# A change to a kernel

A Trainium2 kernel in raw Bass. Each change is traced through the code before it is run; then its result is given, and at the end why.

## The inputs

From the reference program:

~~~python
kernel_name = 'mk_prb_d4_jaxref_r8_e63c30'
~~~

The reference program's inputs, by name, type and shape:

~~~text
L0_attn_x: float32 [4, 1024, 128]
L0_attn_W: float32 [128, 128]
L0_attn_bias: float32 [128]
L0_ffn_W_r: float32 [128, 128]
L0_ffn_W_k: float32 [128, 128]
L0_ffn_W_v: float32 [128, 128]
L0_ffn_mu_r: float32 [128]
L0_ffn_mu_k: float32 [128]
L1_attn_qkv: float32 [128, 3, 16, 64]
L1_attn_out_w: float32 [16, 64, 128]
L1_attn_rpe_bias: float32 [16, 256]
L1_ffn_gate_w: float32 [128, 8]
L1_ffn_gate_b: float32 [8]
L1_ffn_w1: float32 [8, 128, 512]
L1_ffn_b1: float32 [8, 512]
L1_ffn_w2: float32 [8, 512, 128]
L1_ffn_b2: float32 [8, 128]
L1_ffn_ln_g: float32 [128]
L1_ffn_ln_b: float32 [128]
L2_attn_Wq: float32 [128, 128]
L2_attn_Wk: float32 [128, 128]
L2_attn_Wv: float32 [128, 128]
L2_attn_Wo: float32 [128, 128]
L2_ffn_router_w: float32 [128, 8]
L2_ffn_router_b: float32 [8]
L2_ffn_w1: float32 [8, 128, 512]
L2_ffn_b1: float32 [8, 512]
L2_ffn_w2: float32 [8, 512, 128]
L2_ffn_b2: float32 [8, 128]
L2_ffn_ow1: float32 [128, 512]
L2_ffn_ob1: float32 [512]
L2_ffn_ow2: float32 [512, 128]
L2_ffn_ob2: float32 [128]
L3_attn_conv_w: float32 [128, 1, 3]
L3_attn_maa_x: float32 [128]
L3_attn_maa_w: float32 [128]
L3_attn_maa_k: float32 [128]
L3_attn_maa_v: float32 [128]
L3_attn_maa_r: float32 [128]
L3_attn_maa_g: float32 [128]
L3_attn_maa_w1: float32 [128, 160]
L3_attn_maa_w2: float32 [5, 32, 128]
L3_attn_time_decay: float32 [128]
L3_attn_decay_w1: float32 [128, 64]
L3_attn_decay_w2: float32 [64, 128]
L3_attn_Wr: float32 [128, 128]
L3_attn_Wk: float32 [128, 128]
L3_attn_Wv: float32 [128, 128]
L3_attn_Wg: float32 [128, 128]
L3_attn_Wo: float32 [128, 128]
L3_attn_ln_w: float32 [128]
L3_attn_ln_b: float32 [128]
L3_attn_gate_w: float32 [128, 128]
L3_attn_gate_b: float32 [128]
L3_ffn_W_r: float32 [128, 128]
L3_ffn_W_k: float32 [128, 128]
L3_ffn_W_v: float32 [128, 128]
L3_ffn_mu_r: float32 [128]
L3_ffn_mu_k: float32 [128]
~~~

## The kernel

This version passes the check below. Parts that the changes do not touch are left out, as marked.

~~~python
import concourse.bass as bass
from concourse import mybir
from contextlib import ExitStack
import numpy as np
F32 = mybir.dt.float32
BF16 = mybir.dt.bfloat16
U32 = mybir.dt.uint32
I32 = mybir.dt.int32
ALU = mybir.AluOpType
ACT = mybir.ActivationFunctionType
AX = mybir.AxisListType
P = 128
B, T = 4, 1024
N = B * T
NT = N // P
TT = T // P
CH = 512
CT = CH // P
TP = T + 2
LN_EPS = 1e-5
class Phase:
    def __init__(self, nc, tag):
        self.nc, self.tag, self.ctx, self.sems = nc, tag, ExitStack(), []
    def sb(self, name, shape, dt=F32):
        return self.ctx.enter_context(self.nc.sbuf_tensor(f"{self.tag}_{name}", shape, dt))
    def ps(self, name, shape=(P, CH), dt=F32):
        return self.ctx.enter_context(self.nc.psum_tensor(f"{self.tag}_{name}", list(shape), dt))
    def sem(self, name):
        s = self.nc.alloc_semaphore(f"{self.tag}_{name}")
        self.sems.append(s)
        return s
    def end(self):
        self.nc.clear_and_free_semaphores(self.sems)
        self.nc.all_engine_barrier()
        self.ctx.close()
def load_columns(sp, sem, dst, src, lo=0, hi=None):
# ... lines 37 to 42 left out
    ph = Phase(nc, "init")
    loaded, made = ph.sem("loaded"), ph.sem("made")
    small_in, blank, scanned, filled, cut = (ph.sem(n) for n in ("smallin", "blank", "scanned", "filled", "cut"))
# ... lines 46 to 55 left out
        def _(sp):
            lo, n = rpe
            sp.dma_start(G["WA"][0:H, lo:lo + n + 1], wts[0][0:H, lo:lo + n + 1]).then_inc(small_in, 16)
            sp.dma_start(G["X"][:, :, :], G["x_dram"].rearrange("(n p) d -> p n d", p=P)).then_inc(loaded, 16)
            n = 16 + load_columns(sp, loaded, G["WA"], wts[0], 0, first)
            sp.wait_ge(loaded, n)
# ... lines 62 to 84 left out
            dve.tensor_tensor_scan(t1[:, K:K + S], G["WA"][0:H, rpe[0]:rpe[0] + S], zero[:, 0:S], 0.0, ALU.add,
                                   ALU.add).then_inc(scanned, 1)
            dve.tensor_scalar(t2, dist, G["WA"][0:H, slopes[0]:slopes[0] + 1], None, ALU.mult).then_inc(cut, 1)
# ... lines 88 to 106 left out
def layernorm(nc, G, tag, loads=None):
    ph = Phase(nc, tag)
    X, XNT = G["X"], G["XNT"]
    stats = ph.sb("stats", [P, NT, 6])
    mean, half, sq, m2, var, sd, rstd = (ph.sb(n, [P, NT]) for n in ("mean", "half", "sq", "m2", "var", "sd", "rstd"))
    XR = G["XR"]
    H = NT // 2
    NB = 4
    pst = [ph.ps(f"t{i}") for i in range(NB)]
    stats_done, mv_done, sd_done, rstd_done = (ph.sem(n) for n in ("stats", "mv", "sd", "rstd"))
    xn_dve, tr_done, out_done = (ph.sem(n) for n in ("xndve", "tr", "out"))
    def scale(engine, n):
# ... lines 119 to 122 left out
            def _(sp):
                loads(sp)
# ... lines 125 to 163 left out
        def _(act):
            def deviation(h):
                cut = slice(h * H, (h + 1) * H)
                act.wait_ge(mv_done, h + 1)
                act.activation(sd[:, cut], var[:, cut], ACT.Sqrt, bias=G["eps"][:, 0:1], scale=0.25).then_inc(sd_done, 1)
            deviation(0)
            for c in range(NT // CT):
                b, h = divmod(c, TT // CT)
                if c == H // CT:
                    deviation(1)
                act.wait_ge(tr_done, c + 1)
                act.copy(XNT[:, b, 1 + h * CH:1 + (h + 1) * CH], pst[c % NB][:, :]).then_inc(out_done, 1)
        @block.tensor
        def _(pe):
            for c in range(NT // CT):
                pe.wait_ge(xn_dve, c + 1)
                if c >= NB:
                    pe.wait_ge(out_done, c - NB + 1)
                for k in range(CT):
                    ins = pe.transpose(pst[c % NB][:, k * P:(k + 1) * P], XR[:, c * CT + k, :], G["ident"][:, :])
                ins.then_inc(tr_done, 1)
    ph.end()
def channel_mix(nc, G, tag, wr, wk, wv, mu_r, mu_k, attn=None):
    ph = Phase(nc, tag)
    X, XNT = G["X"], G["XNT"]
# ... lines 189 to 199 left out
    dx_done, mixed, rk_done, sig_done, relu_done, k2_done, v_done, prod_done, delta_done, tr_done, x_done, wc_psum, wc_done = (
        ph.sem(n) for n in names)
    def tokens(c, by):
        return XNT[:, c // 2, by + c % 2 * CH:by + (c % 2 + 1) * CH]
    with nc.Block() as block:
        @block.vector
        def _(dve):
# ... lines 207 to 227 left out
            def add(c):
                dve.wait_ge(tr_done, c + 1)
                rows = X[:, c * CT:(c + 1) * CT, :]
                dve.tensor_tensor(rows, rows, pst[c % NV][:, :].rearrange("p (k d) -> p k d", k=CT), ALU.add).then_inc(x_done, 1)
# ... lines 232 to 246 left out
        def _(act):
            for c in range(NC):
                s = c % 2
                act.wait_ge(rk_done, c + 1)
                act.activation(kr[:, s, :], psk[s][:, :], ACT.Relu).then_inc(relu_done, 1)
                if c >= 2:
                    act.wait_ge(v_done, c - 1)
                act.wait_ge(relu_done, c + 1)
                act.activation(k2[:, s, :], kr[:, s, :], ACT.Square).then_inc(k2_done, 1)
                if c >= 2:
                    act.wait_ge(delta_done, c - 1)
                act.activation(sig[:, s, :], psr[s][:, :], ACT.Sigmoid).then_inc(sig_done, 1)
        @block.tensor
        def _(pe):
# ... lines 261 to 272 left out
            def second(c):
# ... lines 274 to 277 left out
                pe.matmul(psv[c % NV][:, :], wv, k2[:, s, :], start=True, stop=True).then_inc(v_done, 1)
            def turn(c):
                s = c % 2
                pe.wait_ge(delta_done, c + 1)
                if c >= NV:
                    pe.wait_ge(x_done, c - NV + 1)
# ... lines 284 to 292 left out
            for c in range(NC):
                second(c)
                if c:
                    turn(c - 1)
                if c + 2 < NC:
# ... lines 298 to 304 stand in the diff
    D = P // HG
    first_trip, end_trip = trips
    TRIPS = end_trip - first_trip
    NG = 2 * TRIPS
    IT = NG * B
    U = HG * TT
    K = P - 1
    chunks = [(i, c, u) for i in range(TT) for c in range(i // CT + 1) for u in range(HG)]
    turns = [(i, u, c) for i in range(TT) for u in range(HG) for c in range(i // CT + 1)]
    R = len(chunks)
    chunk_at = {key: k for k, key in enumerate(chunks)}
    turn_at = {key: k for k, key in enumerate(turns)}
    HALF = R // 2
    NB = 4
    wq, wk, wv, wo = ph.sb("wq", [P, P]), ph.sb("wk", [P, P]), ph.sb("wv", [P, P]), ph.sb("wo", [P, P])
# ... lines 320 to 324 left out
    V = [w2[:, s * T:(s + 1) * T].rearrange("p (j d) -> p j d", j=TT) for s in range(2)]
    mU = [w2[:, (2 + s) * T:(3 + s) * T] for s in range(2)]
    nmax, first_max = ph.sb("nmax", [P, U]), ph.sb("firstmax", [P, U])
    rsum, rinv = ph.sb("rsum", [P, U]), ph.sb("rinv", [P, U])
    pS = [ph.ps(f"S{i}") for i in range(NB)]
    pT = [ph.ps(f"T{i}") for i in range(2)]
    pO = ph.ps("O")
    pP = ph.ps("P")
    zeroed, w_ok, wv_ok, wo_ok = (ph.sem(n) for n in ("zeroed", "wok", "wvok", "wook"))
# ... lines 334 to 340 stand in the diff
    PROJECT = {0: 0, 1: 1, 2: 2, 3: 3, 6: 4, 7: 5}
    OUT = {4: 0, 5: 1}
    def length(i):
        return (i + 1) * P
    def span(i, c):
        return c * CH, min((c + 1) * CH, length(i))
    def soft(i, u):
# ... lines 348 to 364 stand in the diff
            def load(g, s):
                for u in range(HG):
                    src = bass.AP(tab.tensor, ((g + 2 * first_trip) * HG + u) * (K + T), [[1, P], [1, T]])
                    sp.dma_start(tb[:, s, u, :], src).then_inc(tb_in[s], 16)
# ... lines 369 to 388 stand in the diff
                                       ALU.mult).then_inc(n_sb, 1)
            pool.memset(wo[:, :], 0.0)
            pool.memset(mU[1], 0.0).then_inc(zeroed, 1)
            g0 = 2 * first_trip
            pool.tensor_copy(wq[:, :], wq_all[:, g0 * P:(g0 + 1) * P])
# ... lines 394 to 417 stand in the diff
                kind, half = divmod(job, 2)
                if kind < 2:
                    pe.matmul(pP[:, :], (wq, wk)[kind][:, :], XNT[:, b, 1 + half * CH:1 + (half + 1) * CH],
                              start=True, stop=True).then_inc((q_ps, k_ps)[kind], 1)
                else:
                    for t in range(CT):
                        i = half * CT + t
                        ins = pe.matmul(pP[:, t * P:(t + 1) * P], XNT[:, b, 1 + i * P:1 + (i + 1) * P], wv[:, :],
                                        start=True, stop=True)
                    ins.then_inc(v_ps, 1)
            def evacuated(it, job):
                if job == 0:
                    pe.wait_ge(v_sb, it * 2 + 2)
# ... lines 431 to 434 left out
                elif job == 4:
                    pe.wait_ge(x_sb, it * 2 + 2)
                else:
                    pe.wait_ge(v_sb, it * 2 + 3)
            def output(it, s, j):
                if j == 0:
                    pe.wait_ge(o_sb, it * 2 + 1)
                else:
                    pe.wait_ge(x_sb, it * 2 + 1)
                for t in range(CT):
                    ins = pe.matmul(pP[:, t * P:(t + 1) * P], mU[1 - s][:, (j * CT + t) * P:(j * CT + t + 1) * P], wo[:, :],
                                    start=True, stop=True)
# ... lines 447 to 453 stand in the diff
                    pe.wait_ge(k_sb, at * 2 + 2)
                lo, hi = span(i0, c)
                for u in range(HG):
                    k = chunk_at[i0, c, u]
                    half = slice(u * D, (u + 1) * D)
                    pe.wait_ge(s_sb, at * R + k + 1)
                    pe.matmul(pS[k % NB][:, 0:hi - lo], Qf[half, b0 % 2, i0 * P:(i0 + 1) * P], Kf[half, b0 % 2, lo:hi],
                              start=True, stop=True).then_inc(s_ps, 1)
            def turn(it, i, u):
                pe.wait_ge(n_sb, it * U + i * HG + u + 1)
                for c in range(i // CT + 1):
                    k = turn_at[i, u, c]
                    pe.wait_ge((t_sb_a, t_sb_d)[k % 2], it * HALF + k // 2 + 1)
                    lo, hi = span(i, c)
# ... lines 468 to 471 left out
            def values(it, s, i):
# ... lines 473 to 475 left out
                if i == 0:
                    pe.wait_ge(v_sb, it * 2 + 2)
                if i in (0, CT):
                    pe.wait_ge(o_sb, it * 2 + i // CT + 1)
                for j in range(i + 1):
                    for u in range(HG):
                        half = slice(u * D, (u + 1) * D)
# ... lines 483 to 496 stand in the diff
                            pe.wait_ge(wv_ok, g + 2)
# ... lines 498 to 505 stand in the diff
                    turn(it, i, 1)
                    for c in range(2):
                        scores(it, b, i + LEAD, c)
                    if i >= 1:
                        values(it, s, i - 1)
                values(it, s, TT - 1)
            pe.wait_ge(zeroed, 1)
            pe.wait_ge(w_ok, 1)
            pe.wait_ge(wv_ok, 1)
            for job in range(6):
                if job in (1, 2):
                    pe.wait_ge(q_sb, job)
                elif job in (3, 4):
                    pe.wait_ge(k_sb, job - 2)
                elif job == 5:
                    pe.wait_ge(v_sb, 1)
# ... lines 522 to 529 stand in the diff
        def _(act):
            def project_v(p, s, half):
                act.wait_ge(v_ps, 2 * p + half + 1)
                act.copy(V[s][:, half * CT:(half + 1) * CT, :], pP[:, :].rearrange("p (k d) -> p k d", k=CT))\
                   .then_inc(v_sb, 1)
            def project_k(p, s, half):
                act.wait_ge(k_ps, 2 * p + half + 1)
# ... lines 537 to 542 stand in the diff
                    act.activation(soft(i0, u), soft(i0, u), ACT.Exp, bias=nmax[:, n:n + 1], scale=-1.0,
                                   accum_out=rsum[:, n:n + 1]).then_inc(p_sb, 1)
            def copies(it, i, u):
                for c in range(i // CT + 1):
                    k = turn_at[i, u, c]
                    if k % 2 == 0:
                        lo, hi = span(i, c)
                        act.wait_ge(t_ps, it * R + k + 1)
                        act.copy(PT[:, i % 2 * HG + u, lo:hi], pT[0][:, 0:hi - lo]).then_inc(t_sb_a, 1)
# ... lines 552 to 570 stand in the diff
            for half in range(2):
                project_k(0, 0, half)
            for half in range(2):
# ... lines 574 to 605 stand in the diff
                                             scalar=start, op0=ALU.add, op1=ALU.min, accum_out=peak).then_inc(s_sb, 1)
            def copies(it, i, u):
                for c in range(i // CT + 1):
                    k = turn_at[i, u, c]
                    if k % 2:
                        lo, hi = span(i, c)
                        dve.wait_ge(t_ps, it * R + k + 1)
# ... lines 613 to 618 stand in the diff
                dve.wait_ge(y_ps, it * 2 + j + 1)
# ... lines 620 to 646 stand in the diff
def alibi_attention(nc, G, V9, qstack, kstack, w1, w2, ybuf, R):
    ph = Phase(nc, "a2")
    HU = V9.shape[2]
    IT = V9.shape[1]
# ... lines 651 to 653 left out
    ROW = (slice(0, SR), slice(64, 64 + SR))
    NS = 3
    mix = G["XR"][:, :, :].rearrange("p a b -> p (a b)").rearrange("p (i t c) -> p i t c", i=IT, t=TT)
# ... lines 657 to 677 left out
    LEAD = 6
# ... lines 679 to 681 left out
    zeroed, consts, cleared = ph.sem("zeroed"), ph.sem("consts"), ph.sem("cleared")
    stack_in = [ph.sem(f"stackin{s}") for s in range(NS)]
    mrow_in = [ph.sem(f"mrowin{s}") for s in range(NS)]
    ring_in, ring_out, m_part, m_row = (ph.sem(n) for n in ("ringin", "ringout", "mpart", "mrow"))
    e_ps, e_sb, weighed, o_sb, r_inv = (ph.sem(n) for n in ("eps", "esb", "weighed", "osb", "rinvs"))
    def ahead(it, n):
        at, k = (it + 2, n - LEAD) if n >= LEAD else (it + 1, n + LEAD)
# ... lines 689 to 700 left out
    for it in range(IT):
# ... lines 702 to 712 left out
    with nc.Block() as block:
# ... lines 714 to 740 left out
        def _(sp):
            def load(it):
                s, h = it % NS, it * HU
                for half in range(2):
                    for dst, src in ((QS, qstack), (KS, kstack)):
                        sp.dma_start(dst[s][ROW[half], :, :], bass.AP(src.tensor, (h + half) * SR * T,
                                                                      [[T, SR], [2 * SR * T, HW], [1, T]]))\
                          .then_inc(stack_in[s], 16)
# ... lines 749 to 930 left out
    ph = Phase(nc, "a2o")
    X = G["X"]
    mix = G["XR"][:, :, :].rearrange("p a b -> p (a b)").rearrange("p (i t c) -> p i t c", i=4 * B, t=TT)
    rows = ph.sb("rows", [P, 2, CT, 4, 32])
# ... lines 935 to 962 left out
        def _(act):
            for c in range(chunks):
                act.wait_ge(t_ps, c + 1)
                if c >= 2:
                    act.wait_ge(y_ps, c - 1)
                act.copy(mT[:, c % 2, :], pT[c % 2][:, :]).then_inc(t_sb, 1)
        @block.vector
        def _(dve):
            def gather(c):
                b, h = divmod(c, TT // CT)
                if c >= 2:
                    dve.wait_ge(t_ps, c - 1)
                dve.tensor_copy(rows[:, c % 2, :, :, :].rearrange("p t g d -> p g t d"),
                                mix[:, 4 * b:4 * b + 4, h * CT:(h + 1) * CT, :]).then_inc(r_sb, 1)
            gather(0)
            dve.wait_ge(R["gathered"], 16 * NT)
            for c in range(chunks):
                if c + 1 < chunks:
                    gather(c + 1)
                dve.wait_ge(y_ps, c + 1)
                xv = X[:, c * CT:(c + 1) * CT, :]
                dve.tensor_tensor(xv, xv, pY[c % 2][:, :].rearrange("p (k d) -> p k d", k=CT), ALU.add).then_inc(y_sb, 1)
    ph.end()
def moe_route(nc, G, gw, gb, R):
    ph = Phase(nc, "f1r")
    XNT, XR = G["XNT"], G["XR"]
    E, W, TL = 8, R["width"], R["tiles"]
    slot, eid, sel, share = R["slot"], R["eid"], R["sel"], R["share"]
    wide = [P, NT, E]
# ... lines 992 to 1001 left out
    part = ph.sb("part", [P, 1])
# ... lines 1003 to 1007 left out
        ph.sem(n) for n in ("const", "own", "biassb", "biasps", "lgps", "bothsb", "cntps", "difsb", "exsb"))
    ends_sb, ends_ps, past_sb, eid_ps, rows_out = (
        ph.sem(n) for n in ("endssb", "endsps", "pastsb", "eidps", "rowsout"))
# ... lines 1011 to 1013 left out
        def _(sp):
            sp.dma_start(R["rows"].rearrange("(n p) d -> p n d", p=P), XR[:, :, :]).then_inc(rows_out, 16)
            sp.wait_ge(const, 1)
            for k in range(TL // 8):
                sp.dma_start(R["slots"][k * 8 * P:(k + 1) * 8 * P, :].rearrange("(p n) d -> p (n d)", p=P), zrows[:, :])\
                  .then_inc(rows_out, 16)
            sp.wait_ge(rows_out, 16 * (1 + TL // 8))
        @block.gpsimd
        def _(pool):
            pool.memset(zrows[:, :], 0.0).then_inc(const, 1)
            pool.iota(io[:, :, :], [[0, NT], [1, E]], base=0, channel_multiplier=0,
                      allow_small_or_imprecise_dtypes=True).then_inc(const, 1)
            pool.iota(steps[:, :, :], [[0, E], [P, NT]], base=0, channel_multiplier=0,
                      allow_small_or_imprecise_dtypes=True).then_inc(const, 1)
            pool.iota(tile_io[:, :], [[1, TL]], base=0, channel_multiplier=0,
                      allow_small_or_imprecise_dtypes=True).then_inc(const, 1)
            pool.memset(zero[:, :], 0.0).then_inc(const, 1)
            pool.memset(part[:, :], 1.0 / P).then_inc(const, 1)
# ... lines 1032 to 1050 left out
        def _(act):
            act.wait_ge(dif_sb, 1)
            act.activation(ex[:, :], dif[:, :], ACT.Exp).then_inc(ex_sb, 1)
# ... lines 1054 to 1114 left out
def moe_tiles(nc, G, w12, b2, R):
    ph = Phase(nc, "f1t")
    FC, NW = 4, 3
# ... lines 1118 to 1122 left out
    spread, bias = ph.sb("spread", [P, 8 * P]), ph.sb("bias", [P, NW, P])
# ... lines 1124 to 1129 left out
    BL = TL // 8
    rows_in = [ph.sem(f"rowsin{k}") for k in range(BL)]
    rows_out = [ph.sem(f"rowsout{k}") for k in range(2)]
    w_ok, b_ok, x_ps, x_sb, up, gelu, down, sum_sb, y_sb, spread_ps, spread_sb = (
        ph.sem(n) for n in ("wok", "bok", "xps", "xsb", "up", "gelu", "down", "sumsb", "ysb", "spreadps", "spreadsb"))
    with nc.Block() as block:
        @block.sync
        def _(sp):
            for n in range(3):
                sp.wait_ge(R["sent"][n], 16 * len(range(n, 2 * NT, 3)))
            for k in range(BL):
                sp.dma_start(xs[:, k * 8:(k + 1) * 8, :], slots[k * 8 * P:(k + 1) * 8 * P, :].rearrange("(t p) d -> p t d", p=P))\
                  .then_inc(rows_in[k], 16)
            for k in range(BL):
                sp.wait_ge(y_sb, (k + 1) * 8)
                sp.dma_start(outs[k * 8 * P:(k + 1) * 8 * P, :].rearrange("(t p) d -> p t d", p=P), ys[:, k % 2, :, :])\
                  .then_inc(rows_out[k % 2], 16)
            for k in range(2):
                sp.wait_ge(rows_out[k], 16 * len(range(k, BL, 2)))
        @block.gpsimd
        def _(pool):
            for t in range(TL):
                e = pool.value_load(eid[0:1, t:t + 1], min_val=0, max_val=7)
                if t >= NW:
                    pool.wait_ge(down, t - NW + 1)
                pool.tensor_copy(wb[:, t % NW, :], w12[:, bass.ds(e * EW, EW)]).then_inc(w_ok, 1)
                if t == 0:
                    pool.wait_ge(spread_sb, 2)
                if t >= NW:
                    pool.wait_ge(sum_sb, t - NW + 1)
                pool.tensor_copy(bias[:, t % NW, :], spread[:, bass.ds(e * P, P)]).then_inc(b_ok, 1)
# ... lines 1161 to 1201 left out
        def _(act):
            for half in range(2):
                act.wait_ge(spread_ps, half + 1)
                act.copy(spread[:, half * CH:(half + 1) * CH], pU[half][:, :]).then_inc(spread_sb, 1)
            for t in range(TL):
                if t >= 2:
                    act.wait_ge(down, t - 1)
                act.wait_ge(up, t + 1)
                for f in range(FC):
                    act.activation(h[:, t % 2, f, :], pU[t % 2][:, f * P:(f + 1) * P], ACT.Gelu,
                                   bias=wb[:, t % NW, FC * P + f:FC * P + f + 1]).then_inc(gelu, 1)
        @block.vector
        def _(dve):
            def inputs(t):
# ... lines 1216 to 1218 left out
                dve.tensor_copy(xT[:, t % 3, :], pX[t % 2][:, :]).then_inc(x_sb, 1)
            def outputs(t):
# ... lines 1221 to 1226 left out
                dve.tensor_tensor(y, pY[t % 2][:, :], bias[:, t % NW, :], ALU.add).then_inc(sum_sb, 1)
# ... lines 1228 to 1236 left out
def routing(nc, G, layer):
    W, TL = P + 1, 2 * NT + 8
    def sb(name, shape, dt):
        return layer.enter_context(nc.sbuf_tensor("f1" + name, shape, dt))
    R = dict(width=W, tiles=TL, slot=sb("slot", [P, 2, NT], U32), eid=sb("eid", [1, TL], I32), sel=sb("sel", [8, TL], F32))
    R["ring"] = G["WA"][:, 0:3 * W].rearrange("p (n w) -> p n w", n=3)
    R["share"] = G["WA"][:, 3 * W:3 * W + 2 * NT].rearrange("p (c n) -> p c n", c=2)
    R["rows"] = nc.dram_tensor("f1_rows", [N, P], F32).ap()
    R["slots"] = nc.dram_tensor("f1_slots", [TL * P, W], F32).ap()
    R["outs"] = nc.dram_tensor("f1_outs", [TL * P, P], F32).ap()
    R["marked"], R["gathered"], R["joined"] = (nc.alloc_semaphore("f1_" + n) for n in ("marked", "gathered", "joined"))
    R["ring_in"] = [nc.alloc_semaphore(f"f1_ringin{n}") for n in range(3)]
    R["sent"] = [nc.alloc_semaphore(f"f1_sent{n}") for n in range(3)]
    return R
def dispatch(R):
    ring, ring_in, sent = R["ring"], R["ring_in"], R["sent"]
    def fetch(sp):
        for k in range(2 * NT):
            if k >= 3:
                sp.wait_ge(sent[k % 3], 16 * (k // 3))
            sp.dma_start(ring[:, k % 3, 0:P], R["rows"][k % NT * P:(k % NT + 1) * P, :]).then_inc(ring_in[k % 3], 16)
    def scatter(pool, k):
        c, t = divmod(k, NT)
        pool.wait_ge(ring_in[k % 3], 16 * (k // 3 + 1))
        pool.tensor_copy(ring[:, k % 3, P:P + 1], R["share"][:, c, t:t + 1]).then_inc(R["marked"], 1)
        pool.wait_ge(R["marked"], k + 1)
# ... lines 1263 to 1271 stand in the diff
        if c == 0:
            pool.indirect_dma_start(out=R["acc"][:, t, :], out_offset=None, in_=R["outs"][:, :], in_offset=place)\
                .then_inc(R["gathered"], 16)
        else:
            if t == 0:
                pool.wait_ge(R["gathered"], 16 * NT)
# ... lines 1278 to 1345 stand in the diff
    E, FC, CAP = 8, 4, 160
    SL = E * CAP
    ST = SL // P
    NC = NT // CT
    used = [0]
    def carve(n):
        lo, used[0] = used[0], used[0] + n
        return G["WA"][:, lo:lo + n]
    yr = carve(SL).rearrange("p (t d) -> p t d", t=ST)
# ... lines 1355 to 1361 left out
    wide = [P, NT, E]
# ... lines 1363 to 1367 left out
        ph.sb(n, [P, NT]) for n in ("eid", "rank", "valid", "inval", "spare", "slot", "scf", "gaf", "tmp"))
# ... lines 1369 to 1374 left out
    pR = ph.ps("R")
    const, zeroed, scattered, loaded, ob_in = (ph.sem(n) for n in ("const", "zeroed", "scattered", "loaded", "obin"))
    bias_sb, bias_ps, lg_ps, own, one_hot, cnt_ps, slots_done = (
        ph.sem(n) for n in ("biassb", "biasps", "lgps", "own", "onehot", "cntps", "slots"))
    o_up, o_relu, o_down, o_sum, o_add = (ph.sem(n) for n in ("oup", "orelu", "odown", "osum", "oadd"))
    v_ps, v_sb, j_ps, j_high, j_rest, j_mid, j_low = (
        ph.sem(n) for n in ("vps", "vsb", "jps", "jhigh", "jrest", "jmid", "jlow"))
    parts_out = [ph.sem(f"partsout{n}") for n in range(NP)]
    bt_ps, bt_sb, up, act_up, dve_up, down, act_down, yt_ps, yt_sb = (
        ph.sem(n) for n in ("btps", "btsb", "up", "actup", "dveup", "down", "actdown", "ytps", "ytsb"))
    SR = qstack.shape[1]
    PAIRS = ((0, 0), (0, 1), (0, 2), (1, 0), (1, 1), (2, 0))
# ... lines 1387 to 1393 left out
    with nc.Block() as block:
        @block.sync
        def _(sp):
            sp.dma_start(ob2, bass.AP(rows.tensor, 2 * P, [[0, P], [1, P]])).then_inc(ob_in, 16)
# ... lines 1398 to 1410 left out
            for n, group in enumerate(groups):
                sp.wait_ge(yt_sb, n + 1)
                lo, hi = group[0], group[-1] + 1
                sp.dma_start(ybuf[lo * P:hi * P, :].rearrange("(t p) d -> p t d", p=P), yr[:, lo:hi, :]).then_inc(R["stored"], 16)
# ... lines 1415 to 1435 left out
        def _(pe):
# ... lines 1437 to 1527 left out
            def turn(n):
                group = groups[n]
# ... lines 1530 to 1696 left out
def wkv(nc, G, tag, w, mixer, spare, out):
    ph = Phase(nc, tag)
    X, XNT = G["X"], G["XNT"]
# ... lines 1700 to 1703 left out
    def tile(name, pair=False):
# ... lines 1705 to 1707 left out
    r, k, dec, g, gate, xv = (tile(n, True) for n in ("r", "k", "dec", "g", "gate", "xv"))
    ca, dx, x5, t5a, xw, xk, xr, xg = (tile(n) for n in ("ca", "dx", "x5", "t5a", "xw", "xk", "xr", "xg"))
    yg, yc, sq, rs = (tile(n) for n in ("yg", "yc", "sq", "rs"))
# ... lines 1711 to 1714 left out
    eps, centre, less = ph.sb("geps", [P, 1]), ph.sb("centre", [P, P]), ph.sb("less", [P, 1])
# ... lines 1716 to 1726 left out
    low = [t[:, 0:CH] for t in (*pV, pY)]
    high = [t[:, CH:T] for t in (*pV, pY)]
    l_dx, l_mixed, l_rk, l_relu, l_k2, l_sig, l_v, l_delta, l_tr, l_x = (
        ph.sem(n) for n in ("ldx", "lmixed", "lrk", "lrelu", "lk2", "lsig", "lv", "ldelta", "ltr", "lx"))
# ... lines 1731 to 1733 left out
        ph.sem(n) for n in ("consts", "casb", "x5sb", "decsb", "xvsb", "rssb", "g1sb", "g2sb", "gnsb", "ygsb"))
    dx1, dx2, xv1, ln_sb, de_sb, yc_sb = (ph.sem(n) for n in ("dx1", "dx2", "xv1", "lnsb", "desb", "ycsb"))
    v_ps, kv_ps, scanned, sum_sb, sr_sb, y_ps, c_ps = (
        ph.sem(n) for n in ("vps", "kvps", "scanned", "sumsb", "srsb", "yps", "cps"))
# ... lines 1738 to 1742 left out
    NEXT = {0: ("t5a", "t5b", "gate"), 1: ("m_w",), 2: ("d1", "m_k"), 3: ("d2", "m_v"), 4: ("k", "m_r"), 5: ("r", "m_g"), 6: ("g",)}
    LAST = {0: ("cen",), 1: ("var",), 6: ("out",)}
    def products(b, v):
        after = [(kind, b + 1) for kind in NEXT.get(v, ()) if b + 1 < B]
# ... lines 1747 to 1760 left out
    with nc.Block() as block:
# ... lines 1762 to 1782 left out
        def _(pool):
            pool.memset(eps[:, :], GN_EPS)
            pool.memset(Sb[:, :, T:T + 1], 0.0).then_inc(consts, 1)
            for b in range(B):
                for v in range(HK):
                    n, s = b * HK + v, v % 2
                    if v == 0:
                        pool.wait_ge(emptied["r"], 2 * b + 2)
                    if n >= 2:
                        pool.wait_ge(y_ps, n - 1)
                    pool.wait_ge(scanned, n + 1)
                    if n:
                        pool.wait_ge(sr_sb, n)
                    pool.tensor_tensor(Ss[:, :], Sf[s][:, :], Sb[:, s, 1:T + 1], ALU.add).then_inc(sum_sb, 1)
                    pool.wait_ge(sum_sb, n + 1)
                    pool.tensor_tensor(Sr[s][:, :], Ss[:, :], r[b % 2][:, :], ALU.mult).then_inc(sr_sb, 1)
# ... lines 1799 to 2037 left out
        def _(dve):
# ... lines 2039 to 2073 left out
            def output(b):
                for h in range(2):
                    dve.wait_ge(c_ps, place["out", b, h] + 1)
                    lo = b * TT + h * CT
# ... lines 2078 to 2097 left out
            def collect(c):
                rows = X[:, c * CT:(c + 1) * CT, :]
                dve.wait_ge(l_tr, c + 1)
                if c == EARLY:
                    dve.wait_ge(emptied["out"], 2 * B - 2)
                dve.tensor_tensor(rows, rows, high[SLOT[c]].rearrange("p (k d) -> p k d", k=CT), ALU.add).then_inc(l_x, 1)
# ... lines 2104 to 2169 left out
def pack(inputs):
    a = {k: np.asarray(v) for k, v in inputs.items()}
    cols, at = [[], [], []], {}
    def put(name, m, part=0):
# ... lines 2174 to 2176 left out
        at[name] = (part, sum(c.shape[1] for c in cols[part]), m.shape[1])
# ... lines 2178 to 2210 left out
    w2 = a["L3_attn_maa_w2"]
# ... lines 2212 to 2220 left out
    rows = np.stack([a["L1_ffn_ln_g"], a["L1_ffn_ln_b"], a["L2_ffn_ob2"]])
    return [np.ascontiguousarray(np.concatenate(c, 1)) for c in cols] + [np.ascontiguousarray(rows)], at
def build(nc, x, wts, rows, out, at, stages="0f1g23h"):
    with ExitStack() as ctx:
        def sb(name, shape, dt=F32):
            return ctx.enter_context(nc.sbuf_tensor(name, shape, dt))
        G = dict(X=sb("X", [P, NT, P]), XNT=sb("XNT", [P, B, TP]), XR=sb("XR", [P, NT, P]),
                 WA=sb("WA", [P, max(wts[0].shape[1], wts[2].shape[1])]), ident=sb("ident", [P, P]),
                 tri=sb("tri", [P, P]), ones=sb("ones", [P, P]), eps=sb("eps", [P, 1]), x_dram=x)
        G["in1"], G["in2"], G["tab_out"] = (nc.alloc_semaphore(n) for n in ("in1", "in2", "tabout"))
        inner = ExitStack()
        G["WB"] = inner.enter_context(nc.sbuf_tensor("WB", [P, wts[1].shape[1]], F32))
        def w(name, rows=P):
            part, lo, n = at[name]
            return (G["WA"], G["WB"], G["WA"])[part][0:rows, lo:lo + n]
        tab1 = nc.dram_tensor("tab1", [16, P - 1 + T], F32).ap()
# ... lines 2237 to 2248 left out
        qkvo = [(G["WA"])[0:P, at[n][1]:at[n][1] + 1152] for n in ("L1q", "L1k", "L1v", "L1o")]
        low, high = w("w12")[:, 0:4 * T], w("w12")[:, 4 * T:8 * T]
        with ExitStack() as layer:
            R = routing(nc, G, layer)
            moe_route(nc, G, w("gw1"), w("gb1", 8), R)
# ... lines 2254 to 2261 stand in the diff
            ybuf = nc.dram_tensor("slot_out", [8 * 160 + 1, P], F32).ap()
            with nc.sbuf_tensor("V9", [P, 4 * B, 4, TT, 9], F32) as V9, nc.sbuf_tensor("f2place", [P, NT], U32) as place:
                R = dict(place=place, stores=3, stored=nc.alloc_semaphore("f2_stored"), gathered=nc.alloc_semaphore("f2_gathered"))
                front(nc, G, w("rw"), w("rb", 8), w("x1"), w("xb1"), w("x2"), w("xb2"), w("ow1"), w("ob1"), w("ow2"), rows, buf,
# ... lines 2266 to 2269 left out
        in3 = nc.alloc_semaphore("in3")
        layernorm(nc, G, "n3", lambda sp: sp.wait_ge(in3, load_columns(sp, in3, G["WA"], wts[2])))
        if "3" in stages:
# ... lines 2273 to 2276 left out
            free = wts[2].shape[1]
            spare = [G["WA"][:, lo:lo + T] for lo in range(free, G["WA"].shape[1] - T + 1, T)]
            rows = G["XR"][:, :, :].rearrange("p n d -> p (n d)")
# ... lines 2280 to 2285 left out
    packed, at = pack(inputs)
# ... lines 2287 to 2293 left out
~~~

## The check

Each version is built for the chip and then run in the instruction-level simulator with its race detector on. The run must end, and the outputs must be finite and agree with the reference within bounds. A version can fail by a data race, a semaphore race, a deadlock, NaN or inf, wrong values, a read of memory that it has not written, or a refusal by the build. The simulator fills memory that was never written with NaN and refuses most reads of bytes that still belong to an earlier tile.

## Change 1, to the kernel above

~~~diff
--- before.py
+++ after.py
@@ -298,7 +298,7 @@
                     first(c + 2)
             turn(NC - 1)
     ph.end()
-def attention(nc, G, tag, wq_all, wk_all, wv_all, wo_all, tab, scale, w1, w2, trips, sp_extra, pool_extra):
+def attention(nc, G, tag, wq_all, wk_all, wv_all, wo_all, tab, scale, w1, w2, trips, sp_extra, pool_extra, join=None):
     ph = Phase(nc, tag)
     X, XNT, XR = G["X"], G["XNT"], G["XR"]
     HG = 2
@@ -334,7 +334,6 @@
     tb_in = [ph.sem(f"tbin{s}") for s in range(2)]
     q_ps, k_ps, v_ps, q_sb, k_sb, v_sb = (ph.sem(n) for n in ("qps", "kps", "vps", "qsb", "ksb", "vsb"))
     s_ps, s_sb, p_sb, r_inv, n_sb = (ph.sem(n) for n in ("sps", "ssb", "psb", "rinvs", "nsb"))
-    passed_dve, passed_pool = ph.sem("passeddve"), ph.sem("passedpool")
     t_ps, t_sb_a, t_sb_d, pv_ps, o_sb, y_ps, x_sb = (
         ph.sem(n) for n in ("tps", "tsba", "tsbd", "pvps", "osb", "yps", "xsb"))
     LEAD = 3
@@ -348,17 +347,12 @@
         return (S_low, S_high)[i % 4 // 2][:, i % 2 * HG + u, 0:length(i)]
     def ahead(it, b, i):
         return it + i // TT, (b + i // TT) % B, i % TT
-    def loops(eng, body):
-        for gp in range(2):
+    def loops(body):
+        for g in range(NG):
             for b in range(B):
-                body(0, gp, b)
-        if TRIPS > 1:
-            with eng.Fori(1, TRIPS) as g2:
-                for gp in range(2):
-                    for b in range(B):
-                        body(g2, gp, b)
-    def number(g2, gp, b):
-        return g2 * (2 * B) + (gp * B + b)
+                body(g, b)
+    def number(g, b):
+        return g * B + b
     with nc.Block() as block:
         @block.sync
         def _(sp):
@@ -369,20 +363,18 @@
             for s in range(2):
                 load(s, s)
             sp_extra(sp)
-            if TRIPS > 1:
-                with sp.Fori(0, TRIPS - 1) as g2:
-                    for gp in range(2):
-                        sp.wait_ge(s_sb, (number(g2, gp, 0) + B) * R + NB)
-                        load(g2 * 2 + (gp + 2), gp)
+            for g in range(2, NG):
+                sp.wait_ge(s_sb, number(g - 1, 0) * R + NB)
+                load(g, g % 2)
             for s in range(2):
                 sp.wait_ge(tb_in[s], 16 * NG)
-            sp.sem_inc(tb_in[0], 32)
         @block.gpsimd
         def _(pool):
             def normalise(it, i):
                 at, _, i0 = ahead(it, 0, i)
+                if at >= IT:
+                    return
                 pool.wait_ge(r_inv, at * TT + i0 + 1)
-                pool.sem_inc(passed_pool, 1)
                 for u in range(HG):
                     n = i0 * HG + u
                     pool.tensor_scalar(soft(i0, u), soft(i0, u), rinv[:, n:n + 1], 1.0, ALU.mult,
@@ -394,24 +386,26 @@
             pool.tensor_copy(wk[:, :], wk_all[:, g0 * P:(g0 + 1) * P]).then_inc(w_ok, 1)
             pool.tensor_copy(wv[:, :], wv_all[:, g0 * P:(g0 + 1) * P]).then_inc(wv_ok, 1)
             normalise(0, 0)
-            def body(g2, gp, b):
-                it = number(g2, gp, b)
-                g = g2 * 2 + (gp + g0)
+            def body(g, b):
+                it = number(g, b)
+                this, after = (slice((g0 + n) * P, (g0 + n + 1) * P) for n in (g, g + 1))
                 for i in range(TT):
                     normalise(it, i + 1)
-                    if isinstance(it, int):
+                    if it < 2 * B:
                         pool_extra(pool, it * TT + i)
-                    if b == 2 and i == 5:
+                    if join:
+                        join["pool"](pool, it * TT + i)
+                    if b == 2 and i == 5 and g + 1 < NG:
                         pool.wait_ge(k_ps, it * 2 + 4)
-                        pool.tensor_copy(wq[:, :], wq_all[:, bass.ds((g + 1) * P, P)])
-                        pool.tensor_copy(wk[:, :], wk_all[:, bass.ds((g + 1) * P, P)]).then_inc(w_ok, 1)
-                    if b == 3 and i == 1:
+                        pool.tensor_copy(wq[:, :], wq_all[:, after])
+                        pool.tensor_copy(wk[:, :], wk_all[:, after]).then_inc(w_ok, 1)
+                    if b == 3 and i == 1 and g + 1 < NG:
                         pool.wait_ge(v_ps, it * 2 + 2)
-                        pool.tensor_copy(wv[:, :], wv_all[:, bass.ds((g + 1) * P, P)]).then_inc(wv_ok, 1)
+                        pool.tensor_copy(wv[:, :], wv_all[:, after]).then_inc(wv_ok, 1)
                     if b == 0 and i == 6:
                         pool.wait_ge(y_ps, it * 2 + 2)
-                        pool.tensor_copy(wo[:, :], wo_all[:, bass.ds(g * P, P)]).then_inc(wo_ok, 1)
-            loops(pool, body)
+                        pool.tensor_copy(wo[:, :], wo_all[:, this]).then_inc(wo_ok, 1)
+            loops(body)
         @block.tensor
         def _(pe):
             def project(p, b, job):
@@ -447,7 +441,7 @@
                 ins.then_inc(y_ps, 1)
             def scores(it, b, i, c):
                 at, b0, i0 = ahead(it, b, i)
-                if (i0, c, 0) not in chunk_at:
+                if at >= IT or (i0, c, 0) not in chunk_at:
                     return
                 if i0 == 0:
                     pe.wait_ge(q_sb, at * 2 + 2)
@@ -483,14 +477,13 @@
                         ins = pe.matmul(pO[half, i % CT * P:(i % CT + 1) * P], V[s][:, j, half],
                                         PT[:, i % 2 * HG + u, j * P:(j + 1) * P], start=(j == 0), stop=(j == i))
                 ins.then_inc(pv_ps, 1)
-            def body(g2, gp, b):
-                it = number(g2, gp, b)
-                g = g2 * 2 + gp
+            def body(g, b):
+                it = number(g, b)
                 s = b % 2
                 after = (b + 1) % B
                 for i in range(TT):
                     turn(it, i, 0)
-                    if i in PROJECT:
+                    if i in PROJECT and it + 1 < IT:
                         if b == B - 1 and PROJECT[i] == 0:
                             pe.wait_ge(w_ok, g + 2)
                         if b == B - 1 and PROJECT[i] == 4:
@@ -498,8 +491,10 @@
                         evacuated(it, PROJECT[i])
                         project(it + 1, after, PROJECT[i])
                     if i in OUT:
-                        if OUT[i] == 0:
+                        if OUT[i] == 0 and it + 1 < IT:
                             pe.wait_ge(k_sb, it * 2 + 4)
+                        elif OUT[i] == 0:
+                            pe.wait_ge(v_sb, it * 2 + 2)
                         if b == 1 and OUT[i] == 0:
                             pe.wait_ge(wo_ok, g + 1)
                         output(it, s, OUT[i])
@@ -522,8 +517,8 @@
                 project(0, 0, job)
             for i in range(LEAD):
                 scores(0, 0, i, 0)
-            loops(pe, body)
-            pe.wait_ge(v_sb, IT * 2 + 2)
+            loops(body)
+            pe.wait_ge(x_sb, IT * 2)
             for j in range(2):
                 output(IT, 0, j)
         @block.scalar
@@ -537,6 +532,8 @@
                 act.copy(Kf[:, s, half * CH:(half + 1) * CH], pP[:, :]).then_inc(k_sb, 1)
             def exponentials(it, i):
                 at, _, i0 = ahead(it, 0, i)
+                if at >= IT:
+                    return
                 for u in range(HG):
                     n = i0 * HG + u
                     act.wait_ge(s_sb, NB + at * R + chunk_at[i0, i0 // CT, u] + 1)
@@ -552,19 +549,21 @@
             def empty(it, s, c):
                 act.wait_ge(pv_ps, it * TT + CT * (c + 1))
                 act.copy(mU[s][:, c * CH:(c + 1) * CH], pO[:, :]).then_inc(o_sb, 1)
-            def body(g2, gp, b):
-                it = number(g2, gp, b)
+            def body(g, b):
+                it = number(g, b)
                 s = b % 2
                 for i in range(TT):
                     copies(it, i, 0)
-                    if PROJECT.get(i) in (2, 3):
+                    if PROJECT.get(i) in (2, 3) and it + 1 < IT:
                         project_k(it + 1, 1 - s, PROJECT[i] - 2)
-                    if PROJECT.get(i) in (4, 5):
+                    if PROJECT.get(i) in (4, 5) and it + 1 < IT:
                         project_v(it + 1, 1 - s, PROJECT[i] - 4)
                     copies(it, i, 1)
                     if i == CT + 1:
                         empty(it, s, 0)
                     exponentials(it, i + 2)
+                    if join:
+                        join["scalar"](act, it * TT + i)
                 empty(it, s, 1)
             act.sem_inc(t_sb_a, 1)
             act.sem_inc(o_sb, 1)
@@ -574,32 +573,31 @@
                 project_v(0, 0, half)
             for i in range(2):
                 exponentials(0, i)
-            loops(act, body)
+            loops(body)
         @block.vector
         def _(dve):
             def project_q(p, s, half):
                 dve.wait_ge(q_ps, 2 * p + half + 1)
                 dve.tensor_scalar(Qf[:, s, half * CH:(half + 1) * CH], pP[:, :], scale, None, ALU.mult).then_inc(q_sb, 1)
-            def bias(g2, gp, b, i, c):
-                it = number(g2, gp, b)
+            def bias(g, b, i, c):
+                it = number(g, b)
                 at, b0, i0 = ahead(it, b, i)
-                if (i0, c, 0) not in chunk_at:
+                if at >= IT or (i0, c, 0) not in chunk_at:
                     return
-                table = (gp + (i >= TT and b == B - 1)) % 2
+                group = at // B
+                table = group % 2
                 if i0 == 0 and b0 == 0:
-                    dve.wait_ge(tb_in[table], g2 * 32 + (64 if gp == 1 and i >= TT else 32))
+                    dve.wait_ge(tb_in[table], 32 * (group // 2 + 1))
                 L = length(i0)
                 lo, hi = span(i0, c)
                 first, end = L - 1 - lo, L - hi - 1
                 for u in range(HG):
                     n, k = i0 * HG + u, chunk_at[i0, c, u]
                     dve.wait_ge(s_ps, at * R + k + 1)
-                    dve.sem_inc(passed_dve, 1)
                     peak = nmax[:, n:n + 1] if c == i0 // CT else first_max[:, n:n + 1]
                     start = 3.0e38
                     if c == 1:
                         dve.wait_ge(s_sb, NB + at * R + chunk_at[i0, 0, u] + 1)
-                        dve.sem_inc(passed_dve, 1)
                         start = first_max[:, n:n + 1]
                     dve.tensor_tensor_reduce(out=soft(i0, u)[:, lo:hi], in0=pS[k % NB][:, 0:hi - lo],
                                              in1=tb[:, table, u, first:(end if end >= 0 else None):-1], scale=-1.0,
@@ -613,6 +611,8 @@
                         dve.tensor_copy(PT[:, i % 2 * HG + u, lo:hi], pT[1][:, 0:hi - lo]).then_inc(t_sb_d, 1)
             def inverse(it, i):
                 at, _, i0 = ahead(it, 0, i)
+                if at >= IT:
+                    return
                 dve.wait_ge(p_sb, at * U + i0 * HG + HG)
                 dve.reciprocal(rinv[:, i0 * HG:i0 * HG + HG], rsum[:, i0 * HG:i0 * HG + HG]).then_inc(r_inv, 1)
             def add(it, b, j):
@@ -620,27 +620,31 @@
                 i = b * TT + j * CT
                 xv = X[:, i:i + CT, :]
                 dve.tensor_tensor(xv, xv, pP[:, :].rearrange("p (k d) -> p k d", k=CT), ALU.add).then_inc(x_sb, 1)
-            def body(g2, gp, b):
-                it = number(g2, gp, b)
+            def body(g, b):
+                it = number(g, b)
                 s = b % 2
                 for i in range(TT):
                     copies(it, i, 0)
                     inverse(it, i + 1)
                     if i in OUT:
+                        if join:
+                            join["settled"](dve, it * TT + i)
                         add(it, (b - 1) % B, OUT[i])
-                    if PROJECT.get(i) in (0, 1):
+                    if PROJECT.get(i) in (0, 1) and it + 1 < IT:
                         project_q(it + 1, 1 - s, PROJECT[i])
                     copies(it, i, 1)
                     for c in range(2):
-                        bias(g2, gp, b, i + LEAD, c)
+                        bias(g, b, i + LEAD, c)
+                    if join:
+                        join["vector"](dve, it * TT + i, x_sb, 2 * it + sum(k <= i for k in OUT))
             dve.sem_inc(s_sb, NB)
             dve.sem_inc(t_sb_d, 1)
             for half in range(2):
                 project_q(0, 0, half)
             for i in range(LEAD):
-                bias(0, 0, 0, i, 0)
+                bias(0, 0, i, 0)
             inverse(0, 0)
-            loops(dve, body)
+            loops(body)
             for j in range(2):
                 add(IT, B - 1, j)
     ph.end()
@@ -1263,9 +1267,10 @@
         pool.indirect_dma_start(out=R["slots"][:, :], out_offset=bass.IndirectOffsetOnAxis(ap=R["slot"][:, c, t:t + 1], axis=0),
                                 in_=ring[:, k % 3, :], in_offset=None).then_inc(sent[k % 3], 16)
     return fetch, scatter
-def collect(G, R, wts):
+def collect(G, R, wts, join):
     def fetch(sp):
         G["in2_n"] = load_columns(sp, G["in2"], G["WB"], wts[1])
+        join["load"](sp)
     def gather(pool, k):
         c, t = divmod(k, NT)
         place = bass.IndirectOffsetOnAxis(ap=R["slot"][:, c, t:t + 1], axis=0)
@@ -1278,68 +1283,82 @@
             pool.indirect_dma_start(out=R["acc"][:, t, :], out_offset=None, in_=R["outs"][:, :], in_offset=place,
                                     compute_op=ALU.add).then_inc(R["joined"], 16)
     return fetch, gather
-def moe_join(nc, G, rows, R):
-    ph = Phase(nc, "f1j")
+def moe_join(nc, G, rows, R, free):
     X, acc = G["X"], R["acc"]
-    lng, lnb = ph.sb("lng", [P, P]), ph.sb("lnb", [P, P])
-    stats = ph.sb("stats", [P, NT, 6])
-    mv = ph.sb("mv", [P, NT, 2])
-    sd, rstd, shift = (ph.sb(n, [P, NT]) for n in ("sd", "rstd", "shift"))
-    on = ph.sb("on", [P, NT, P])
-    rows_in, st_done, mv_done, sd_done, rs_done, sh_done, on_done, g_done, x_done = (
-        ph.sem(n) for n in ("rowsin", "st", "mv", "sd", "rs", "sh", "on", "g", "x"))
-    wide = [P, CT, P]
-    with nc.Block() as block:
-        @block.sync
-        def _(sp):
-            sp.dma_start(lng[:, :], bass.AP(rows.tensor, 0, [[0, P], [1, P]])).then_inc(rows_in, 16)
-            sp.dma_start(lnb[:, :], bass.AP(rows.tensor, P, [[0, P], [1, P]])).then_inc(rows_in, 16)
-            sp.wait_ge(rows_in, 32)
-        @block.scalar
-        def _(act):
-            for c in range(NT // CT):
-                cols = slice(c * CT, (c + 1) * CT)
-                act.wait_ge(mv_done, c + 1)
-                act.activation(sd[:, cols], mv[:, cols, 1], ACT.Sqrt, bias=G["eps"][:, 0:1]).then_inc(sd_done, 1)
-            for c in range(NT // CT):
-                act.wait_ge(sh_done, c + 1)
-                for k in range(CT):
-                    t = c * CT + k
-                    ins = act.activation(on[:, t, :], acc[:, t, :], ACT.Identity, bias=shift[:, t:t + 1], scale=rstd[:, t:t + 1])
-                ins.then_inc(on_done, 1)
-        @block.gpsimd
-        def _(pool):
-            pool.wait_ge(rows_in, 32)
-            for c in range(NT // CT):
-                v = on[:, c * CT:(c + 1) * CT, :]
-                pool.wait_ge(on_done, c + 1)
-                pool.tensor_tensor(v, v, lng[:, :].unsqueeze(1).to_broadcast(wide), ALU.mult).then_inc(g_done, 1)
-        @block.vector
-        def _(dve):
+    used = [0]
+    def carve(n):
+        lo, used[0] = used[0], used[0] + n
+        assert used[0] <= free
+        return G["WA"][:, lo:lo + n]
+    lng, lnb = carve(P), carve(P)
+    stats = carve(6 * NT).rearrange("p (n k) -> p n k", k=6)
+    mean, half, sq, m2, var, sd, rstd, shift = (carve(NT) for _ in range(8))
+    rows_in, st_done, sd_done, sh_done, on_done, x_done = (
+        nc.alloc_semaphore("f1j_" + n) for n in ("rowsin", "st", "sd", "sh", "on", "x"))
+    PAIRS = NT // 2
+    wide = [P, 2, P]
+    STATS, MOMENTS, ROOT, SHIFT, SCALE = 72, 80, 85, 88, 92
+    def load(sp):
+        sp.dma_start(lng, bass.AP(rows.tensor, 0, [[0, P], [1, P]])).then_inc(rows_in, 16)
+        sp.dma_start(lnb, bass.AP(rows.tensor, P, [[0, P], [1, P]])).then_inc(rows_in, 16)
+        sp.wait_ge(rows_in, 32)
+    def settled(dve, step):
+        pairs = min((step - SCALE - 1) // 3, PAIRS)
+        if pairs > 0:
+            dve.wait_ge(x_done, pairs)
+    def vector(dve, step, x_sb, outputs):
+        if step == STATS:
             dve.wait_ge(R["joined"], 16 * NT)
-            for c in range(NT // CT):
-                for t in range(c * CT, (c + 1) * CT):
-                    ins = dve.bn_stats(stats[:, t, :], acc[:, t, :])
+        if STATS <= step < STATS + 8:
+            for t in range((step - STATS) * CT, (step - STATS + 1) * CT):
+                ins = dve.bn_stats(stats[:, t, :], acc[:, t, :])
+            if step == STATS + 7:
                 ins.then_inc(st_done, 1)
-                dve.wait_ge(st_done, c + 1)
-                for t in range(c * CT, (c + 1) * CT):
-                    ins = dve.bn_aggr(mv[:, t, :], stats[:, t, :])
-                ins.then_inc(mv_done, 1)
-            for c in range(NT // CT):
-                cols = slice(c * CT, (c + 1) * CT)
-                dve.wait_ge(sd_done, c + 1)
-                dve.reciprocal(rstd[:, cols], sd[:, cols]).then_inc(rs_done, 1)
-                dve.wait_ge(rs_done, c + 1)
-                dve.scalar_tensor_tensor(shift[:, cols], mv[:, cols, 0], -1.0, rstd[:, cols], ALU.mult, ALU.mult)\
-                   .then_inc(sh_done, 1)
-            dve.wait_ge(rows_in, 32)
-            for c in range(NT // CT):
-                xv = X[:, c * CT:(c + 1) * CT, :]
-                dve.tensor_tensor(xv, xv, lnb[:, :].unsqueeze(1).to_broadcast(wide), ALU.add).then_inc(x_done, 1)
-                dve.wait_ge(x_done, 2 * c + 1)
-                dve.wait_ge(g_done, c + 1)
-                dve.tensor_tensor(xv, xv, on[:, c * CT:(c + 1) * CT, :], ALU.add).then_inc(x_done, 1)
-    ph.end()
+        if step == MOMENTS:
+            dve.wait_ge(st_done, 1)
+            dve.tensor_tensor(mean, stats[:, :, 1], stats[:, :, 4], ALU.add)
+            dve.tensor_tensor(half, stats[:, :, 1], stats[:, :, 4], ALU.subtract)
+            dve.tensor_tensor(m2, stats[:, :, 2], stats[:, :, 5], ALU.add).then_inc(st_done, 1)
+        if step == MOMENTS + 1:
+            dve.wait_ge(st_done, 2)
+            dve.tensor_scalar(mean, mean, 0.5, None, ALU.mult)
+            dve.tensor_tensor(sq, half, half, ALU.mult)
+            dve.tensor_scalar(m2, m2, 4.0 / P, None, ALU.mult).then_inc(st_done, 1)
+        if step == MOMENTS + 2:
+            dve.wait_ge(st_done, 3)
+            dve.tensor_tensor(var, sq, m2, ALU.add).then_inc(st_done, 1)
+        if step == SHIFT:
+            dve.wait_ge(sd_done, 1)
+            dve.reciprocal(rstd, sd).then_inc(sh_done, 1)
+            dve.wait_ge(sh_done, 1)
+            dve.scalar_tensor_tensor(shift, mean, -1.0, rstd, ALU.mult, ALU.mult).then_inc(sh_done, 1)
+        pair, part = divmod(step - SCALE - 1, 3)
+        if 0 <= pair < PAIRS and part == 2:
+            xv = X[:, 2 * pair:2 * pair + 2, :]
+            dve.wait_ge(on_done, 3 * pair + 3)
+            dve.wait_ge(x_sb, outputs)
+            dve.tensor_tensor(xv, xv, acc[:, 2 * pair:2 * pair + 2, :], ALU.add).then_inc(x_done, 1)
+    def scalar(act, step):
+        if step == ROOT:
+            act.wait_ge(st_done, 4)
+            act.activation(sd, var, ACT.Sqrt, bias=G["eps"][:, 0:1], scale=0.25).then_inc(sd_done, 1)
+    def pool(eng, step):
+        pair, part = divmod(step - SCALE, 3)
+        if not 0 <= pair < PAIRS:
+            return
+        v = acc[:, 2 * pair:2 * pair + 2, :]
+        if part == 0:
+            if pair == 0:
+                eng.wait_ge(sh_done, 2)
+                eng.wait_ge(rows_in, 32)
+            for t in (2 * pair, 2 * pair + 1):
+                ins = eng.tensor_scalar(acc[:, t, :], acc[:, t, :], rstd[:, t:t + 1], shift[:, t:t + 1], ALU.mult, ALU.add)
+        else:
+            row, op = ((lng, ALU.mult), (lnb, ALU.add))[part - 1]
+            eng.wait_ge(on_done, 3 * pair + part)
+            ins = eng.tensor_tensor(v, v, row.unsqueeze(1).to_broadcast(wide), op)
+        ins.then_inc(on_done, 1)
+    return dict(load=load, settled=settled, vector=vector, scalar=scalar, pool=pool)
 def front(nc, G, rw, rb, w1, b1, w2, b2, ow1, ob1, ow2, rows, buf, ybuf, wq, wk, wv, V9, qstack, kstack, scale, R):
     ph = Phase(nc, "f2")
     X, XNT, XR = G["X"], G["XNT"], G["XR"]
@@ -2254,8 +2273,8 @@
             attention(nc, G, "a1", *qkvo, tab1, 64 ** -0.5, G["WB"][:, 0:4 * T], G["WB"][:, 4 * T:8 * T], (0, 1), *dispatch(R))
             moe_tiles(nc, G, w("w12"), w("b2", 8), R)
             R["acc"] = layer.enter_context(nc.sbuf_tensor("f1acc", [P, NT, P], F32))
-            attention(nc, G, "a1b", *qkvo, tab1, 64 ** -0.5, low, high, (1, 4), *collect(G, R, wts))
-            moe_join(nc, G, rows, R)
+            join = moe_join(nc, G, rows, R, at["L1q"][1])
+            attention(nc, G, "a1b", *qkvo, tab1, 64 ** -0.5, low, high, (1, 4), *collect(G, R, wts, join), join)
         layernorm(nc, G, "n2", lambda sp: sp.wait_ge(G["in2"], G["in2_n"]))
         if "2" in stages:
             buf = nc.dram_tensor("slots", [8 * 160 + N, P], F32).ap()
~~~

### Trace

1. Hunks in order.
   - `attention` gains `join=None`. `passed_dve` and `passed_pool` go.
   - `loops(body)` becomes a static loop over `g` and `b`, with `number(g, b) = g*B+b`.
   - SP: table loads for `g` in 2..NG-1. The extra `sp.sem_inc(tb_in[0], 32)` goes.
   - Pool, PE, ACT and DVE get `at >= IT` and `it + 1 < IT` guards plus join hooks.
   - The last `output` waits on `x_sb` instead of `v_sb`.
   - `collect` calls `join["load"]`.
   - `moe_join` stops being a phase and becomes hooks working in `G["WA"]` columns and in `acc`, with six semaphores of its own.
   - `build` makes the join before `a1b`.

2. Sizes. `a1` has trips (0,1): NG=2, IT=8, steps 0..63. `a1b` has (1,4): NG=6, IT=24, steps 0..191. U=16. R = 2*(4*1+4*2) = 24, a multiple of NB=4, so bank `k % NB` stays continuous between iterations.

3. Tables. Can a bias read a table not yet loaded, or one being overwritten? Group g uses slot g%2 and waits `32 * (group // 2 + 1)`. Each load posts two DMAs of 16.
   - Groups 0, 2 and 4 need 32, 64 and 96 on `tb_in[0]`, and the loads give exactly those, each a full total.
   - The reload of group 2 waits `s_sb >= number(1,0)*24+4 = 100`: the seed 4 plus 96 biases, so every bias of group 0 is done.
   - Group 5 waits 16*24+4 = 388, which covers group 3.
   - SP ends at 16*6 = 96 per slot.
   - The dropped extra 32 has no wait left that counts on it.

4. Tail guards. Does any consumer wait for something now skipped? At it=23, lookahead gives at=24 for scores, bias, exponentials, inverse and normalise, and all five return. Projections are skipped on PE, ACT (2,3,4,5) and DVE (0,1) by the same `it + 1 < IT`. Pool's `wq`, `wk` and `wv` copies stop at g=5. The PE waits `w_ok, g+2` and `wv_ok, g+2` sit inside the projecting branch, so g is at most 4 and the greatest wait is 6; the copies give 1+5 = 6.

5. Bank `pP` at the tail. Normally `output(it, s, 0)` waits `k_sb >= it*2+4`. At it=23 nothing was projected in that iteration, so the last user is V job 5 for p=23, evacuated when `v_sb` reaches 2*23+2 = 48. The new branch waits `it*2+2 = 48`. After the loops PE waits `x_sb >= 48`, which is all the adds for it 0..23. `output(24, 0, 0)` then waits `o_sb >= 49`: the seed 1 plus 48 empties. It reads mU[1], which it=23 (s=1) wrote. j=1 waits `x_sb` 49, which the first trailing add gives. The bank is always emptied before it is rewritten.

6. Weights. `wo` for g is copied at b=0, i=6 after `y_ps >= it*2+2`, when both outputs of that step's previous head group are done. PE waits `wo_ok, g+1` at b=1. `after` and `this` carry `g0`, as the old indices did. The `it < 2 * B` test selects steps 0..63, the same trips that had an int `it` before.

7. The removed `passed_*` increments: no printed wait names either one. The data waits beside them stay.

8. Gather to statistics. Pool issues 64 gathers at steps 0..63, the second half after `gathered >= 512`. DVE at step 72 waits `joined >= 512`, the full count of 32 accumulating DMAs. Can DVE stall Pool here? Pool's step 63 needs `r_inv` for step 64, which DVE gives at step 63, so there is no cycle.

9. Statistics. Steps 72..79 run four `bn_stats` each, 32 tiles, with one increment on the last. VectorE is strict FIFO by the Trainium skill's PSUM page, so the last completing covers the rest. Each read-back has a semaphore wait: `st_done` 1 at step 80, 2 at 81, 3 at 82, and ACT waits 4 at 85. That matters because the Vector engine page says a same-engine read-after-write is not safe without one. `mean`, `sq` and `m2` in step 81 touch separate buffers.
   Algebra: with even and odd halves of 64, variance = (M2e+M2o)/128 + ((me-mo)/2)^2 = 0.25*(half^2 + 4/P*m2). `scale=0.25` plus eps agrees. The names and scale match `layernorm`, whose own arithmetic lines are left out; columns 2 and 5 must be sums of squared deviations.

10. ACT at step 85 needs DVE's step 82. DVE there needs exponentials only up to step 83, issued by ACT at step 81. DVE at 88 waits `sd_done`, then `sh_done` 1 before using `rstd`, and raises `sh_done` to 2. Pool at 92 waits 2. No cycle appears.

11. Pool parts. Pair p runs at steps 92+3p, 93+3p and 94+3p, with `on_done` going to 3p+1, 3p+2 and 3p+3. The waits `3*pair+part` are 3p+1 and 3p+2. For p=0: 1, 2, 3; p=8: 25, 26, 27; p=15: 46, 47, 48. Could Q7 cores race? The in-place work is elementwise, each core on its own 16 partitions, and each part waits for the preceding one. Both pointer scalars are fp32 and in SBUF, and nothing is in PSUM. `acc` is overwritten only after the bn_stats reads, through `sh_done`.

12. X updates. DVE adds pair p at the end of step 95+3p after `on_done >= 3p+3`, from Pool's step 94+3p. It also waits on `x_sb >= 2*it + count`. At step 95 (it=11, i=7) that is 24, the adds it has already issued. Conversely `settled` must count pairs issued earlier: at step s that is (s-93)//3. At s=100 it gives 2, and pairs at 95 and 98 were issued; at s=141 it gives 16, and the last pair is at 140. No wait runs ahead of its own increment. The trailing adds follow waits of 16. X is read by no other printed part of attention, which takes XNT.

13. Cross-stall. Pool's step 94+3p needs `r_inv` from DVE's step 94+3p, before DVE's stall at 95+3p. Pool's b=0, i=6 wait on `y_ps` comes after that step's join and needs DVE only through step i=4, whose possible stall needs Pool's i=3. No cycle.

14. Carve. 128+128+192+256 = 704 columns below `at["L1q"][1]`, asserted. `ring` and `share` took 3*129+64 = 451 of the same columns; their use ended in `a1`, and `moe_tiles` waits `sent` before `a1b`. The packing order is left out, so whether 704 fits, and whether w12 (scratch in `a1b`) lies clear of it, is not visible. `lng` and `lnb` are DMA-written before use by `rows_in >= 32`, waited by Pool as well. Six semaphores outlive the old phase, a small growth.

15. Weighing. No printed line shows a fault. The riskiest new access is the interleaved update of X by attention adds and pair adds, closed by `dve.wait_ge(x_sb, outputs)` and `dve.wait_ge(x_done, pairs)`. What remains open is the unseen column layout. The forecast is a pass.

Verdict before the run: it passes the check (chance of passing: 86 in 100).

### Result

The version passed the check. It also gave the right result on a Trainium2 chip.

## Why change 1 passed

A near version deadlocked:

~~~text
DeadlockException: Deadlock detected!
simulate(): machine quiescent with 51 timeline(s) still parked — deadlock:
  core 0 I-10405: parked on SemWait { wait: SyncWait { sync_type: semaphore, id: 133, ant_name: Some("a1b_rinvs"), wait_mode: sem_ge_imm, wait_value: Some(104), wait_reg: None }, receive_overhead_ns: 35 }
  core 0 I-14373: parked on SemWait { wait: SyncWait { sync_type: semaphore, id: 137, ant_name: Some("a1b_tsbd"), wait_mode: sem_ge_imm, wait_value: Some(153), wait_reg: None }, receive_overhead_ns: 29 }
[cut]
~~~

From that version to this one:

~~~diff
--- before.py
+++ after.py
@@ -1304,5 +1304,5 @@
         sp.wait_ge(rows_in, 32)
     def settled(dve, step):
-        pairs = min((step - SCALE) // 3, PAIRS)
+        pairs = min((step - SCALE - 1) // 3, PAIRS)
         if pairs > 0:
             dve.wait_ge(x_done, pairs)
~~~

The easiest place to break is `settled`, which DVE calls before `add` at steps with i = 4 or 5. Pair p's X update and its `x_done` increment come at the end of step 95+3p, in `join["vector"]`. So `settled` at step s may wait only for pairs from earlier steps: `pairs = min((step - SCALE - 1) // 3, PAIRS)`, that is (s-93)//3. At step 100 it gives 2 (pairs of steps 95 and 98); at 101 still 2.

The near version's (s-92)//3 gives 3 at step 101 (it=12, i=5), but pair 2 adds at the end of that same step. DVE would wait on its own later increment.

The printed waits fit, though the cut message does not show DVE's own. `a1b_rinvs` 104 is `normalise` for step 103, issued in Pool's step 102; DVE's last `inverse`, before `settled` in step 101, left 103. `a1b_tsbd` 153 is PE's turn 17 of it=12 (144+8+1); the copy of turn 15, in `copies(it, 5, 1)`, comes after `settled`, so the count is 152. The rule, from code and message: an in-order engine must not wait for an increment that it issues later itself.

The trace in hindsight. Step 12 decided it: (s-93)//3 with samples at 100 and 141, and "No wait runs ahead of its own increment". Its two samples recount: 2 and 16. It did not try step 101, where a numerator one larger, the near version's (s-92)//3, would fail, but the general count covers it. Step 1 is loose: PE gets the guards but no join hook, and Pool's `wq`, `wk` and `wv` copies are guarded by `g + 1 < NG`; nothing later rests on it. Step 14 rested on left-out lines for the column packing, and step 9 on the left-out `layernorm` arithmetic; the pass, in the simulator and on the chip, settles that the carve assertion holds and the values agree.

To carry over. When work is spread over steps of an in-order queue and a guard waits for the count already done, evaluate the guard at a step that is both a guard step and an increment step, and check which comes first within that step.
